# A change to a kernel

A Trainium2 kernel in raw Bass. Each change is traced through the code before it is run; then its result is given, and at the end why.

## The inputs

From the reference program:

~~~python
kernel_name = 'mk_vit_tower_d1_tok_img768_r4_4915f4'
~~~

The reference program's inputs, by name, type and shape:

~~~text
x: float32 [4, 3, 64, 64]
L0_tok_W0: float32 [64, 48]
L0_tok_b0: float32 [64]
L0_tok_W1: float32 [64, 192]
L0_tok_b1: float32 [64]
L0_tok_W2: float32 [64, 768]
L0_tok_b2: float32 [64]
L0_tok_Wf: float32 [192, 192]
L0_tok_bf: float32 [192]
L0_tok_idx0: int32 [4096]
L0_tok_idx1: int32 [1024]
L0_tok_idx2: int32 [256]
L0_attn_W_qkv: float32 [2304, 192]
L0_attn_W_out: float32 [192, 768]
L0_ffn_Wr: float32 [192, 8]
L0_ffn_w1: float32 [8, 192, 768]
L0_ffn_w3: float32 [8, 192, 768]
L0_ffn_w2: float32 [8, 768, 192]
L0_ffn_s1: float32 [192, 768]
L0_ffn_s3: float32 [192, 768]
L0_ffn_s2: float32 [768, 192]
~~~

## The kernel

This version passes the check below. Parts that the changes do not touch are left out, as marked.

~~~python
from contextlib import ExitStack
import numpy as np
import concourse.bass as bass
from concourse import mybir
ALU = mybir.AluOpType
ACT = mybir.ActivationFunctionType
AX = mybir.AxisListType
F32 = mybir.dt.float32
F32R = mybir.dt.float32r
I32 = mybir.dt.int32
BF16 = mybir.dt.bfloat16
P = 128
B = 4
CH = 3
GP = 16
EMB = 64
N1, C1 = 1024, 12
N2, C2 = 256, 48
X12 = 8 * B * C1 + 2 * B * C2
TOK = 256
N = B * TOK
NT = N // P
D = 192
KC = 2
TAIL = D - P
DW = P + 2 * TAIL
PLANES = 3
HEADS = 12
DH = 64
INNER = HEADS * DH
PAIRS = HEADS // 2
AHEAD = PAIRS // 2
LOGIT_GAIN = 8.0
EXPERTS = 8
FF = 768
FM = FF // P
CAP = 320
CT = (P, P, CAP - 2 * P)
SLOTS = EXPERTS * CAP
# ... lines 40 to 46 stand in the diff
LN_EPS = 1e-5
W13 = 2 * FF
def vit_tower(nc, ins, out):
    with ExitStack() as ctx:
        def sem(name):
            return ctx.enter_context(nc.semaphore(name))
        def sb(name, shape, dt=F32, where=ctx):
            return where.enter_context(nc.sbuf_tensor(name, shape, dt))
        slots_in = nc.dram_tensor("slots_in", [SLOTS, RW], F32, kind="Internal").ap()
        bank = ctx.enter_context(nc.psum_tensor("bank", [P, 8, 512], F32))
# ... lines 57 to 59 left out
        h = sb("h", [P, NT, D])
        x2_lo = sb("x2_lo", [P, KC, N], F32R)
        raw = sb("raw", [P, 2, KC * W13])
        ws = sb("ws", [P, PLANES, W13], F32R)
        we = sb("we", [P, 2, PLANES, W13], F32R)
        w2s = sb("w2s", [P, FM, D])
        w2e = sb("w2e", [P, 2, FM, D])
# ... lines 67 to 69 left out
        wr_raw = sb("wr_raw", [P, KC, EXPERTS])
        wr = sb("wr", [P, PLANES, EXPERTS], F32R)
        stats = sb("stats", [P, NT, 6])
        mv = sb("mv", [P, NT, 2])
        ve = sb("ve", [P, NT])
        hv = sb("hv", [P, NT])
        rstd = sb("rstd", [P, NT])
        nt1 = sb("nt1", [P, NT])
# ... lines 78 to 80 left out
        wq = sb("wq", [P, PLANES, 3 * INNER], F32R, early)
        wo = sb("wo", [P, PAIRS, D], F32, early)
# ... lines 83 to 93 left out
        x1p = sb("x1p", [B * C1, N1], F32, tok)
        g0 = sb("g0", [P, 2, GP, B * CH], F32, tok)
        s0 = sb("s0", [P, 2, B, GP * CH], F32, tok)
        s1g = sb("s1g", [P, B, 96], F32, tok)
# ... lines 98 to 104 left out
        wft = sb("wft", [P, 2, D], F32, tok)
        x0t = sb("x0t", [GP * CH, 2, B, P], F32, tok)
        x1t = sb("x1t", [96, 2, B, 64], F32, tok)
# ... lines 108 to 112 left out
        wq_rest = sb("wq_rest", [P, 3 * INNER], F32, tok)
        tok.close()
        xn = sb("xn", [P, 2, DW], F32, early)
        xt_hi = sb("xt_hi", [P, KC, TOK], F32R, early)
        xt_lo = sb("xt_lo", [P, KC, TOK], F32R, early)
        qs = sb("qs", [P, AHEAD, 2, TOK], F32R, early)
        ks = sb("ks", [P, AHEAD, 2, TOK], F32R, early)
        v = sb("v", [P, 2, INNER], F32, early)
# ... lines 121 to 126 left out
        x2_hi = sb("x2_hi", [P, KC, N], F32R, late)
# ... lines 128 to 148 left out
        xd_hi = sb("xd_hi", [P, KC, CAP], F32R, late)
        xd_lo = sb("xd_lo", [P, KC, CAP], F32R, late)
        ye = sb("ye", [P, 2, 3, D], F32, late)
        consts_in = sem("consts_in")
        idx_in = sem("idx_in")
        wqkv_in = sem("wqkv_in")
# ... lines 155 to 158 left out
        g0_in = [sem("g0_in_half0"), sem("g0_in_half1")]
# ... lines 160 to 178 left out
        x12_split = sem("x12_split")
        picks = sem("picks")
        picked = sem("picked")
        picked_copied = sem("picked_copied")
        turned = sem("turned")
        grouped = sem("grouped")
        grouped_0 = sem("grouped_0")
        dve = sem("dve_step")
        pe_tok = sem("pe_tok")
# ... lines 188 to 193 stand in the diff
        xt_done = sem("xt_done")
        xt_hi_ready = sem("xt_hi_ready")
        xt_lo_ready = sem("xt_lo_ready")
        proj_done = sem("proj_done")
        q_hi_ready = sem("q_hi_ready")
        k_hi_ready = sem("k_hi_ready")
        q_ready = sem("q_ready")
        k_ready = sem("k_ready")
# ... lines 202 to 252 left out
        BY_MATMUL = GP // 2
        BY_DMA = GP - BY_MATMUL
# ... lines 255 to 258 left out
        spread = early_ws[:, 0:BY_MATMUL * P]
        hot = early_ws[:, 1024:1024 + 2 * BY_MATMUL * P].rearrange("p (c n) -> p c n", c=2)
# ... lines 261 to 264 left out
        fine_mask = early_w2s[:, 768:768 + BY_MATMUL * FINE]
        fine_no = early_w2s[:, 896:896 + FINE]
        coarse, whole, fine = (early_w2s[:, 912 + i * BY_MATMUL:912 + (i + 1) * BY_MATMUL] for i in range(3))
        coarse_int = early_w2s[:, 936:936 + BY_MATMUL].bitcast(I32)
        wq_raw = (w2e[:].rearrange("p a m d -> p (a m d)"), wq_rest[:])
        STEPS = ["t2", "o2", "i2_0", "i2_1", "t1", "t0_0", "o1", "a_0", "t0_1a", "a_1a", "t0_1b", "a_1b"]
        STEP = {s: i + 1 for i, s in enumerate(STEPS)}
        FUSED_AT = (((2, 0), (2, 1), (3, 0), (3, 1)), ((6, 0), (1, 0), (3, 0), (3, 1)))
# ... lines 273 to 276 left out
        MSTEPS = [(c, m) for c in range(N // SHARED_CHUNK) for m in range(FM)]
# ... lines 278 to 291 left out
        def _(sp):
            sp.dma_start(idx0[:], ins["idx0"]).then_inc(idx_in, 16)
            sp.dma_start(idx12[:], ins["idx12"].broadcast_to((P, N1 + N2))).then_inc(idx12_in, 16)
            sp.dma_start(patch_no[:], ins["patch_no"]).then_inc(idx12_in, 16)
            sp.dma_start(x12[:], ins["x12"]).then_inc(x12_in, 16)
            sp.dma_start(x0_raw, ins["x0"].rearrange("(p j) c -> p (j c)", p=P)).then_inc(x0_in, 16)
            for dst, src in ((ident, "ident"), (w2t, "w2t"), (w1t, "w1t"), (w0t, "w0t"), (i1m, "i1m"), (i2m, "i2m"),
                             (bcat, "bcat"), (wft, "wft"), (tri, "tri"), (iota8, "iota8"), (token_no, "token_no"),
                             (trash_no, "trash_no")):
                sp.dma_start(dst[:], ins[src]).then_inc(consts_in, 16)
# ... lines 302 to 307 stand in the diff
            sp.wait_ge(scattered, 16 * 2 * NT)
            def load_slots(e, par):
                full = slots_in[bass.ds(e * CAP, 2 * P), :].rearrange("(t p) d -> p t d", p=P)
                sp.dma_start(xd[:, par, 0:2, :], full).then_inc(xd_in[par], 16)
                sp.dma_start(xd[0:CT[2], par, 2, :], slots_in[bass.ds(e * CAP + 2 * P, CT[2]), :]).then_inc(xd_in[par], 16)
            def load_up(e, par):
                sp.wait_ge(raw_split, e + 2)
                sp.dma_start(raw[:, 1 - par], ins["w13"][bass.ds(e + 2, 1)].rearrange("o p c -> (o p) c")).then_inc(raw_in[1 - par], 16)
            def load_down(e, par):
                sp.wait_ge(ye_done, 3 * e + 3)
                sp.dma_start(w2e[:, par], ins["w2"][bass.ds(e + 2, 1)].rearrange("o p m d -> (o p) m d")).then_inc(w2e_in[par], 16)
            load_slots(0, 0)
            load_slots(1, 1)
            for t in range(NT):
                sp.wait_ge(ys_read, t + 1)
                sp.dma_start(out[t * P:(t + 1) * P], h[:, t]).then_inc(out_base, 16)
            load_up(0, 0)
            sp.wait_ge(places_kept, 1)
# ... lines 326 to 328 left out
            sp.wait_ge(places_kept, 2)
            load_slots(3, 1)
            with sp.Fori(1, EXPERTS // 2 - 1) as ee:
                for par in range(2):
# ... lines 333 to 335 left out
                    sp.wait_ge(places_kept, e + 1)
# ... lines 337 to 339 left out
        def _(pool):
            nc.gpsimd.memset(empty[:], 0.0).then_inc(empty_ready, 1)
            pool.wait_ge(idx_in, 16)
            for half in range(2):
                for g in range(BY_DMA if half else GP):
                    c = half * GP + g
                    nc.gpsimd.indirect_dma_start(out=g0[:, half, g, :], out_offset=None, in_=ins["x0"],
                                                 in_offset=bass.IndirectOffsetOnAxis(ap=idx0[:, c:c + 1], axis=0)).then_inc(g0_in[half], 16)
            def hi_piece(n, dst, q):
                w = KC * W13 // HI_PIECES
                cols = slice(q * w, (q + 1) * w)
                x = nc.gpsimd.tensor_scalar(dst[:, 0:2].rearrange("p c n -> p (c n)")[:, cols], raw[:, n % 2, cols], 1.0, 0.0, ALU.mult, ALU.add)
                if q == HI_PIECES - 1:
                    x.then_inc(pool_hi, 1)
            def lo_piece(n, dst, q):
                w = W13 // LO_PIECES
                cols = slice(q * w, (q + 1) * w)
                if q == 0:
                    pool.wait_ge(pool_hi, n + 1)
                x = nc.gpsimd.tensor_tensor(dst[:, 2, cols], raw[:, n % 2, cols], dst[:, 0, cols].bitcast(F32), ALU.subtract)
                if q == LO_PIECES - 1:
                    x.then_inc(pool_lo, 1)
            def tail_piece(n, dst, q):
                w = W13 // LO_PIECES
                cols = slice(q * w, (q + 1) * w)
                if q == 0:
                    pool.wait_ge(pool_lo, n + 1)
                x = nc.gpsimd.tensor_tensor(dst[TAIL:P, 1, cols], raw[TAIL:P, n % 2, W13 + q * w:W13 + (q + 1) * w],
                                            dst[TAIL:P, 1, cols].bitcast(F32), ALU.subtract)
# ... lines 369 to 385 left out
            pieces = [(raw[:, 0, q * W13 // 2:(q + 1) * W13 // 2], ins["w13"][1][:, q * W13 // 2:(q + 1) * W13 // 2], second_raw_in)
                      for q in range(2 * KC)]
# ... lines 388 to 390 left out
            pieces += [(out[TRASH:TRASH + CAP].rearrange("(p r) d -> p r d", r=INIT_ROWS), empty[0:CAP // INIT_ROWS, :, 0:D], trash_zeroed)]
# ... lines 392 to 402 left out
            pool.wait_ge(second_raw_in, 16 * 2 * KC)
# ... lines 404 to 419 left out
            def add_rows(e, par, before=None):
                if before is not None:
                    pool.wait_ge(added[1 - par], before)
                for i, s in enumerate(YE_ORDER):
# ... lines 424 to 428 left out
                    nc.gpsimd.indirect_dma_start(out=out, out_offset=bass.IndirectOffsetOnAxis(ap=wn[0:rows, par, s, 1:2].bitcast(I32), axis=0),
                                                 in_=ye[0:rows, par, s, :], in_offset=None,
                                                 compute_op=ALU.add).then_inc(added[par], 16)
            def next_hi(e, par, landed):
# ... lines 433 to 435 left out
                nc.gpsimd.tensor_scalar(we[:, par, 0:2].rearrange("p c n -> p (c n)"), raw[:, 1 - par], 1.0, 0.0, ALU.mult, ALU.add).then_inc(pool_hi, 1)
# ... lines 437 to 451 left out
        def _(pe):
# ... lines 453 to 467 left out
            for q in range(2):
                for i, part in enumerate((x12_lo, x12_hi)):
                    for k in range(2):
                        at = 8 * B * C1 + (k * B + 2 * q) * C2
# ... lines 472 to 474 left out
            def pick_1(pieces):
                for k in pieces:
                    pe.wait_ge(picks, k + 2)
                    for half in range(2):
                        for i, part in enumerate((x12_lo, x12_hi)):
                            t = mm(bank[0:B * C1, 4 + half, :], part[:, k * B * C1:(k + 1) * B * C1],
# ... lines 481 to 483 left out
            def keep_busy(n):
                for _ in range(n):
                    mm(bank[:, 7, :], x12_hi[:, 0:P], x12_hi[:, 0:512], start=True, stop=True)
# ... lines 487 to 493 left out
            t.then_inc(turned, 1)
            pick_1(range(3, 5))
            pe.wait_ge(grouped, 1)
# ... lines 497 to 508 left out
            def pick_0(u):
                pe.wait_ge(hot_ready, u // 2 + 1)
                for i in range(2):
                    g = 2 * u + i
                    terms = [(c, part) for part in (x0_lo, x0_hi) for c in range(2)]
                    for n, (c, part) in enumerate(terms):
                        t = mm(bank[:, UNIT_BANK[u], i * XC:(i + 1) * XC], hot[:, c, g * P:(g + 1) * P], part[:, c * XC:(c + 1) * XC],
                               start=(n == 0), stop=(n == 3))
                t.then_inc(units_done, 1)
# ... lines 518 to 520 left out
            for half in range(2):
                pe.wait_ge(picked_copied, 2 + half)
                for j in range(4 * half, 4 * half + 4):
                    t = nc.tensor.transpose(bank[:, 0, j * B * C1:(j + 1) * B * C1], x1p[:, j * P:(j + 1) * P], ident[0:B * C1, 0:B * C1])
            t.then_inc(turned, 1)
            pe.wait_ge(x0_split, 2)
            pick_0(0)
            pe.wait_ge(grouped, 2)
            for b in range(B):
                t = nc.tensor.transpose(bank[0:96, 1, b * P:(b + 1) * P], s1g[:, b], ident[:])
            t.then_inc(pe_tok, 1)
            pe.wait_ge(tok_copied, STEP["i2_1"])
            pick_0(1)
# ... lines 534 to 541 left out
            def fuse(half, images):
                for b in images:
                    bk, place = FUSED_AT[half][b]
                    dst = bank[:, bk, place * D:(place + 1) * D]
                    mm(dst, cat_a[:, half, b], wft[:, 0], start=True, stop=False)
                    t = mm(dst, cat_b[:, half, b], wft[0:EMB + 1, 1], start=False, stop=True)
                t.then_inc(fused, 1)
            def spread_level_1(half):
                for q in range(2):
                    t = mm(bank[EMB:P, 4 + half, q * TOK:(q + 1) * TOK], o1s[:, q], i1m[:, half], start=True, stop=True)
# ... lines 552 to 557 stand in the diff
                for c in range(2):
# ... lines 559 to 565 stand in the diff
            pick_0(3)
            spread_level_1(1)
# ... lines 568 to 574 stand in the diff
            level_0(1, 0, 1, "t0_1a").then_inc(pe_tok, 1)
            keep_busy(1)
# ... lines 577 to 583 stand in the diff
                pe.wait_ge(xn_ready, b + 1)
                for c in range(KC):
                    for half in range(2):
                        t = nc.tensor.transpose(bank[:, 6, c * TOK + half * P:c * TOK + (half + 1) * P],
                                                xn[:, half, c * P:(c + 1) * P], ident[:])
                t.then_inc(xt_done, 1)
            def project(col, bk=4):
                product(bank[:, bk, 0:TOK], wq[:, :, col:col + P], xt_hi, xt_lo).then_inc(proj_done, 1)
            def project_first():
                dst, w = bank[:, 4, 0:TOK], wq[:, :, 0:P]
# ... lines 594 to 605 left out
            def project_k(b, p):
                pe.wait_ge(q_ready, PAIRS * b + p + 1)
                project(INNER + p * P)
            def project_ahead(p):
# ... lines 610 to 614 left out
                project(INNER + p * P, 5)
            def project_v(side, sh, bk):
                cols = slice(2 * INNER + side * (INNER // 2), 2 * INNER + (side + 1) * (INNER // 2))
                rows = slice(sh * P, (sh + 1) * P)
                product_by_token(bank[:, bk, 0:INNER // 2], xt_hi[:, :, rows], xt_lo[:, :, rows], wq[:, :, cols]).then_inc(vproj_done, 1)
            def scores(b, p, first=False):
# ... lines 621 to 625 left out
                for half in range(2):
                    cols = slice(half * P, (half + 1) * P)
                    for i, (q_part, k_part) in enumerate(((1, 0), (0, 1), (0, 0))):
                        for side in range(2):
                            rows = slice(side * DH, (side + 1) * DH)
                            t = mm(bank[:, (2 * p + side) % 3, half * TOK:(half + 1) * TOK], qs[rows, at, q_part, cols], ks[rows, at, k_part],
                                   start=(i == 0), stop=(i == 2))
                            if half == 1 and i == 2:
                                t.then_inc(scores_done[side], 1)
# ... lines 635 to 644 left out
            def values(b, p):
# ... lines 646 to 652 left out
                for sh in range(2):
                    for side in range(2):
                        hd = 2 * p + side
                        t = mm(bank[side * DH:(side + 1) * DH, 5, 0:TOK], v[:, sh, hd * DH:(hd + 1) * DH], prob_t[:, hd % 4, sh],
# ... lines 657 to 659 left out
            def project_out(b, half, bk):
                pe.wait_ge(o_ready, PAIRS * b + PAIRS)
                project_out_part(half, bk, range(PAIRS)).then_inc(oproj_done, 1)
            turn_x(0)
            pe.wait_ge(tok_copied, STEP["a_1b"])
            fuse(1, (1,))
            pe.wait_ge(wq_hi_ready, 2)
            def logits(tiles):
                for t in tiles:
                    rows = slice(t * P, (t + 1) * P)
                    x = product_by_token(bank[:, 0, t * EXPERTS:(t + 1) * EXPERTS], x2_hi[:, :, rows], x2_lo[:, :, rows], wr)
                return x
            pe.wait_ge(wq_split, 1)
# ... lines 673 to 680 left out
            pe.wait_ge(h_in, 3)
            fuse(1, (2, 3))
            project_ahead(2)
            pe.wait_ge(h_in, 5)
            turn_probs(0, 0)
            def image(b, last, first=False):
                for hd in range(HEADS):
# ... lines 688 to 706 left out
                    if hd == 3:
                        pe.wait_ge(v_ready, 4 * b + 1)
                        if first:
                            pe.wait_ge(wq_split, 4)
# ... lines 711 to 745 left out
            def project_out_part(half, bk, pairs):
                for p in pairs:
                    t = mm(bank[:, bk, 0:D], ot[:, p, half * P:(half + 1) * P], wo[:, p], start=(p == 0), stop=(p == PAIRS - 1))
                return t
            def turn_x2(q):
# ... lines 751 to 757 left out
                for c in range(KC):
# ... lines 759 to 762 left out
            pe.wait_ge(wq_split, 3)
# ... lines 764 to 767 left out
            def hidden(n, weights, m, x_hi, x_lo, cols, w):
# ... lines 769 to 771 left out
                for half in range(2):
                    at = half * FF + m * P
                    product(bank[:, pair + half, 0:w], weights[:, :, at:at + P], x_hi[:, :, cols],
                            x_lo[:, :, cols]).then_inc(up_done if half else gate_done, 1)
            def shared_part(n, half):
                c, m = MSTEPS[n]
                cols = slice(c * SHARED_CHUNK, (c + 1) * SHARED_CHUNK)
# ... lines 779 to 790 left out
                product(bank[:, up_bank(n) if half else gate_bank(n), :], ws[:, :, at:at + P], x2_hi[:, :, cols],
                        x2_lo[:, :, cols]).then_inc(up_done if half else gate_done, 1)
# ... lines 793 to 829 left out
            def shared_out(t, bk):
                for m in range(FM):
                    x = mm(bank[:, bk, 0:D], hs[:, m, t * P:(t + 1) * P], w2s[:, m], start=(m == 0), stop=(m == FM - 1))
# ... lines 833 to 873 left out
            def turn_slots(e, par, first=False):
# ... lines 875 to 877 left out
                for c in range(KC):
# ... lines 879 to 882 left out
            def expert(e, par, last):
                pe.wait_ge(xd_lo_ready, e + 1)
                pe.wait_ge(raw_split, e + 2)
                for m in range(FM):
                    hidden(len(MSTEPS) + FM * e + m, we[:, par], m, xd_hi, xd_lo, slice(0, CAP), CAP)
# ... lines 888 to 896 left out
                for i, s in enumerate(YE_ORDER):
# ... lines 898 to 902 left out
                    bk = 2 + (3 * par + i) % 2
                    for m in range(FM):
                        if rows == P:
                            t = mm(bank[:, bk, 0:D], he[:, m, s * P:(s + 1) * P], w2e[:, par, m],
                                   start=(m == 0), stop=(m == FM - 1))
                        else:
                            for half in range(2):
                                t = mm(bank[half * rows:(half + 1) * rows, bk, 0:D // 2], he[:, m, s * P:s * P + rows],
                                       w2e[:, par, m, half * (D // 2):(half + 1) * (D // 2)],
# ... lines 912 to 930 left out
        def _(sc):
            fn = nc.scalar.activation
            def copied(step, *ops):
                sc.wait_ge(pe_tok, STEP[step])
                for x in ops:
                    last = x()
                last.then_inc(tok_copied, 1)
            def grouped_rows(dst, src, g):
                return fn(dst.rearrange("p b (g c) -> p g b c", g=g), src.rearrange("p (g b c) -> p g b c", g=g, b=dst.shape[1]), ACT.Copy)
            def copy_picked(half):
                sc.wait_ge(picked, 2 + half)
                fn(x1p[:, half * 512:(half + 1) * 512], bank[0:B * C1, 4 + half, :], ACT.Copy).then_inc(picked_copied, 1)
            sc.wait_ge(picked, 1)
            fn(x2p[:].rearrange("p q n -> p (q n)"), bank[0:2 * C2, 6, :], ACT.Copy).then_inc(picked_copied, 1)
            sc.wait_ge(turned, 1)
            for q in range(2):
                x = grouped_rows(s2g[:, 2 * q:2 * q + 2], bank[:, 7, q * 4 * C2:(q + 1) * 4 * C2], 2)
            x.then_inc(grouped, 1)
            copied("t2", lambda: fn(x2t[:].rearrange("p g b t -> p b g t"), bank[0:96, 0, :].rearrange("p (b g t) -> p b g t", b=B, g=8), ACT.Copy))
            copied("o2", lambda: fn(o2s[:], bank[0:EMB, 2, 0:EMB], ACT.Copy))
            sc.wait_ge(consts_in, 16 * 12)
            for half in range(2):
                copy_picked(half)
# ... lines 954 to 965 stand in the diff
                copied(step, lambda: fn(cat_a[:, half, first:end].rearrange("p b t -> p (b t)"), bank[:, 4 + half, first * P:end * P],
                                        ACT.Identity, bias=bcat[:, 0:1]))
            def copy_h(n, half, b, images):
                bk, place = FUSED_AT[half][b]
                sc.wait_ge(fused, n)
                fn(h[:].rearrange("p (b i) d -> p i b d", i=2)[:, half, b:b + images],
# ... lines 972 to 986 stand in the diff
                fn(xt_hi[:].rearrange("p c t -> p (c t)"), bank[:, 6, :], ACT.Copy).then_inc(xt_hi_ready, 1)
            def hi_part(b, p, n, dst, scale, done):
                sc.wait_ge(proj_done, HEADS * b + n)
                if not (isinstance(b, int) and b == 0 and p < AHEAD):
                    for side in range(2):
                        sc.wait_ge(scores_done[side], PAIRS * b + p - AHEAD + 1)
                fn(dst, bank[:, proj_bank(b, p, n), 0:TOK], ACT.Copy, scale=scale).then_inc(done, 1)
            def copy_q(b, p):
# ... lines 995 to 997 left out
            def copy_v(n, side, sh, bk):
                sc.wait_ge(vproj_done, n)
                fn(v[:, sh, side * (INNER // 2):(side + 1) * (INNER // 2)], bank[:, bk, 0:INNER // 2], ACT.Copy).then_inc(v_ready, 1)
            def exps(b, hd):
                sc.wait_ge(max_ready, HEADS * b + hd + 1)
                at = hd % 3
                for half in range(2):
                    last = fn(prob[:, at, half], bank[:, at, half * TOK:(half + 1) * TOK], ACT.Exp,
                              bias=negmax[:, at, half:half + 1], accum_out=rowsum[:, at, half:half + 1])
                last.then_inc(exp_done, 1)
            def copy_probs(b, hd):
                u = HEADS * b + hd
                sc.wait_ge(pt_done, u + 1)
                if hd >= 4:
                    sc.wait_ge(pv_done, u - 2 - hd % 2)
                fn(prob_t[:, hd % 4].rearrange("p s t -> p (s t)"), bank[:, 3, :], ACT.Copy).then_inc(pt_ready, 1)
            def copy_o(b, p):
                sc.wait_ge(pv_done, HEADS * b + 2 * p + 2)
                fn(ot[:, p], bank[:, 5, 0:TOK], ACT.Copy).then_inc(o_ready, 1)
            copy_x(0)
            copy_h(4, 1, 1, 1)
# ... lines 1019 to 1027 left out
            copy_h(5, 1, 2, 2)
# ... lines 1029 to 1031 left out
            def image(b, last):
                for hd in range(HEADS):
# ... lines 1034 to 1045 left out
                    if hd == 2 * AHEAD - 1 and not last:
                        sc.wait_ge(proj_done, HEADS * (b + 1))
# ... lines 1048 to 1054 left out
                    if hd == 9 and not last:
                        sc.wait_ge(pv_done, HEADS * b + HEADS // 2)
# ... lines 1057 to 1065 left out
            def copy_x2(q):
                sc.wait_ge(x2t_done, q + 1)
                fn(x2_hi[:, :, q * TOK:(q + 1) * TOK], bank[:, X2_BANK[q], :].rearrange("p (c t) -> p c t", c=KC), ACT.Copy).then_inc(x2_hi_ready, 1)
            with sc.Fori(0, B - 1) as b:
                image(b, False)
            image(B - 1, True)
            def silu(n, m, w):
                sc.wait_ge(gate_done, n + 1)
                if not (isinstance(n, int) and n < 2):
                    sc.wait_ge(hid_ready, n - 1)
                bk = gate_bank(n) if isinstance(n, int) and n < len(MSTEPS) else 4 + 2 * (m % 2)
                fn(gate[:, m % 2, 0:w], bank[:, bk, 0:w], ACT.Silu).then_inc(gate_ready, 1)
            silu(0, MSTEPS[0][1], SHARED_CHUNK)
            copy_x2(3)
            sc.wait_ge(lsh_ready, 1)
            fn(big[1][:], big[0][:], ACT.Exp).then_inc(ex_ready, 1)
            for n in range(1, NGAP):
                silu(n, MSTEPS[n][1], SHARED_CHUNK)
            sc.wait_ge(late_zeroed, 4)
            sc.wait_ge(sct_done, 1)
            fn(sc_t[0:EW], bank[0:EW, 0:2, :].rearrange("p a c -> p (a c)"), ACT.Copy).then_inc(sct_copied, 1)
            sc.wait_ge(sct_done, 2)
            fn(oh_t[0:EW, 0], bank[0:EW, 2:4, :].rearrange("p a c -> p (a c)"), ACT.Copy).then_inc(sct_copied, 1)
            fn(noh[:], oh[:, :, :, 0:EXPERTS], ACT.Copy, scale=-1.0).then_inc(noh_ready, 1)
            sc.wait_ge(sct_done, 3)
            fn(oh_t[0:EW, 1], bank[0:EW, 0:2, :].rearrange("p a c -> p (a c)"), ACT.Copy).then_inc(sct_copied, 1)
            for n in range(NGAP, len(MSTEPS)):
                silu(n, MSTEPS[n][1], SHARED_CHUNK)
                if n == NGAP:
                    sc.wait_ge(xn2_ready, NT)
                    fn(xs[:, 1, :, 0:DW], xs[:, 0, :, 0:DW], ACT.Copy).then_inc(xs1_ready, 1)
            def split_slots(e):
                sc.wait_ge(xdt_done, e + 1)
                fn(xd_hi[:], bank[:, 0:KC, 0:CAP], ACT.Copy).then_inc(xd_hi_ready, 1)
            def copy_out(e, par, stored=None):
                if stored is not None:
                    sc.wait_ge(added[par], stored)
                for i, s in enumerate(YE_ORDER):
                    rows = CT[s]
                    sc.wait_ge(ye_done, 3 * e + i + 1)
                    cols = D if rows == P else D // 2
                    fn(ye[0:rows, par, s, 0:cols], bank[0:rows, 2 + (3 * par + i) % 2, 0:cols], ACT.Copy,
# ... lines 1108 to 1117 left out
            with sc.Fori(1, EXPERTS // 2 - 1) as ee:
# ... lines 1119 to 1123 left out
        def _(vec):
            ts, tt, stt = nc.vector.tensor_scalar, nc.vector.tensor_tensor, nc.vector.scalar_tensor_tensor
# ... lines 1126 to 1128 left out
            def step(x):
                x.then_inc(dve, 1)
                steps[0] += 1
                vec.wait_ge(dve, offset[0] + steps[0])
# ... lines 1133 to 1135 left out
            tt(x12_lo[:], x12[:], x12_hi[:].bitcast(F32), ALU.subtract).then_inc(x12_split, 1)
            vec.wait_ge(idx12_in, 32)
            for k in range(2):
                x = ts(onehot[:, N1 * 8 + k * N2:N1 * 8 + (k + 1) * N2], idx12[:, N1:], patch_no[:, 8 + k:9 + k], None, ALU.is_equal)
            x.then_inc(picks, 1)
            for k in range(8):
                ts(onehot[:, k * N1:(k + 1) * N1], idx12[:, 0:N1], patch_no[:, k:k + 1], None, ALU.is_equal).then_inc(picks, 1)
            nc.vector.memset(cat_b[EMB:EMB + 1].rearrange("p h b t -> p (h b t)"), 1.0)
            def split_lo(src, dst, cols, signal):
                tt(dst[:, 2, cols], src[:, 0, cols], dst[:, 0, cols].bitcast(F32), ALU.subtract)
                tt(dst[TAIL:P, 1, cols], src[TAIL:P, 1, cols], dst[TAIL:P, 1, cols].bitcast(F32), ALU.subtract).then_inc(signal, 1)
            vec.wait_ge(wr_in, 16)
            nc.vector.tensor_copy(wr[:, 0:KC], wr_raw[:]).then_inc(wr_split, 1)
            vec.wait_ge(wr_split, 1)
            split_lo(wr_raw, wr, slice(0, EXPERTS), wr_split)
            vec.wait_ge(empty_ready, 1)
# ... lines 1152 to 1163 stand in the diff
                nc.vector.memset(all_ones.bitcast(F32), 1.0)
                ts(whole, places, 1.0, None, ALU.mult)
                ts(fine_no[:, 0:EXPERTS], iota8[:, 0], 0.0, None, ALU.add)
                ts(fine_no[:, EXPERTS:FINE], iota8[:, 0], float(EXPERTS), None, ALU.add)
                step(ts(coarse_int, places, 4, None, ALU.arith_shift_right))
                step(ts(coarse, coarse_int, 1.0, None, ALU.mult))
                for g in range(BY_MATMUL):
                    x = ts(spread[:, g * P:(g + 1) * P], ident[:], coarse[:, g:g + 1], None, ALU.mult)
                    if g % 4 == 3:
                        x.then_inc(rows_ready, 1)
                step(stt(fine, coarse, -float(FINE), whole, ALU.mult, ALU.add))
                tt(fine_mask.rearrange("p (g j) -> p g j", j=FINE), fine_no.unsqueeze(1).to_broadcast([P, BY_MATMUL, FINE]),
                   fine.unsqueeze(2).to_broadcast([P, BY_MATMUL, FINE]), ALU.is_equal).then_inc(x0_split, 1)
                vec.wait_ge(x0_in, 16)
                step(nc.vector.tensor_copy(x0_hi, x0_raw))
                tt(x0_lo, x0_raw, x0_hi.bitcast(F32), ALU.subtract).then_inc(x0_split, 1)
            def heat(i):
                vec.wait_ge(rows_spread, i + 1)
                for c in range(2):
                    x = ts(hot[:, c, i * 512:(i + 1) * 512], bank[:, 1 + 2 * i, :], patch_no[:, 8 + c:9 + c], None, ALU.is_equal)
                x.then_inc(hot_ready, 1)
            def pick_fine(u):
                vec.wait_ge(x0_split, 2)
                vec.wait_ge(units_done, u + 1)
                if u:
                    vec.wait_ge(units_picked, u)
                step(tt(masked.rearrange("p (n c) -> p n c", c=B * CH), bank[:, UNIT_BANK[u], 0:2 * XC].rearrange("p (n c) -> p n c", c=B * CH),
                        fine_mask[:, 2 * u * FINE:2 * (u + 1) * FINE].unsqueeze(2).to_broadcast([P, 2 * FINE, B * CH]), ALU.mult))
                nc.vector.tensor_reduce(g0[:, 1, BY_DMA + 2 * u:BY_DMA + 2 * u + 2], masked.rearrange("p (i j c) -> p i c j", i=2, c=B * CH),
                                        AX.X, ALU.add).then_inc(units_picked, 1)
            def regroup(half):
                if half:
                    vec.wait_ge(units_picked, BY_MATMUL // 2)
                vec.wait_ge(g0_in[half], 16 * (BY_DMA if half else GP))
                nc.vector.tensor_copy(s0[:, half].rearrange("p b (g c) -> p b g c", g=GP),
# ... lines 1199 to 1210 stand in the diff
            def aggregate(t):
                return lambda: nc.vector.bn_aggr(mv2[:, t], stats2[:, t])
            def settle():
                vec.wait_ge(dve, offset[0] + steps[0])
            def tick(n=1):
                for _ in range(n):
                    if chain:
                        settle()
                        chain.pop(0)().then_inc(dve, 1)
                        steps[0] += 1
            def run(fs):
                for f in fs:
                    step(f())
            spread_places()
# ... lines 1225 to 1239 stand in the diff
                    t = 2 * b + half
                    m = mv[:, bass.ds(t, 1), 0]
                    r = rstd[:, bass.ds(t, 1)]
                    for to, cols in ((slice(0, D), slice(0, D)), (slice(D, DW), slice(P, D))):
                        x = ts(xn[:, half, to], h[:, bass.ds(t, 1), cols].rearrange("p o d -> p (o d)"), m, r, ALU.subtract, ALU.mult)
                x.then_inc(xn_ready, 1)
            def rest_x(b):
                vec.wait_ge(xt_hi_ready, b + 1)
                tt(xt_lo[:].rearrange("p c t -> p (c t)"), bank[:, 6, :], xt_hi[:].rearrange("p c t -> p (c t)").bitcast(F32),
                   ALU.subtract).then_inc(xt_lo_ready, 1)
            def rest_q(b, p):
                at = p % AHEAD
                vec.wait_ge(q_hi_ready, PAIRS * b + p + 1)
                stt(qs[:, at, 1], bank[:, 4, 0:TOK], LOGIT_GAIN, qs[:, at, 0].bitcast(F32), ALU.mult, ALU.subtract).then_inc(q_ready, 1)
            def rest_k(b, p):
                at = p % AHEAD
                vec.wait_ge(k_hi_ready, PAIRS * b + p + 1)
                tt(ks[:, at, 1], bank[:, proj_bank(b, p, 2), 0:TOK], ks[:, at, 0].bitcast(F32), ALU.subtract).then_inc(k_ready, 1)
            def head_max(b, hd):
                vec.wait_ge(scores_done[hd % 2], PAIRS * b + hd // 2 + 1)
                nc.vector.tensor_reduce(negmax[:, hd % 3], bank[:, hd % 3, :].rearrange("p (h s) -> p h s", h=2), AX.X, ALU.max,
                                        negate=True).then_inc(max_ready, 1)
            def head_norm(b, hd):
                vec.wait_ge(exp_done, HEADS * b + hd + 1)
                at = hd % 3
                step(nc.vector.reciprocal(rinv[:, at], rowsum[:, at]))
                for half in range(2):
                    x = ts(prob[:, at, half], prob[:, at, half], rinv[:, at, half:half + 1], None, ALU.mult)
                x.then_inc(norm_done, 1)
            normalize(0)
            rest_x(0)
            split_wq(1, slice(0, 1))
            rest_q(0, 0)
            rest_k(0, 0)
            split_wq(1, slice(1, 2))
            head_max(0, 0)
            head_max(0, 1)
            rest_q(0, 1)
            rest_k(0, 1)
            head_norm(0, 0)
# ... lines 1280 to 1283 left out
            split_wq(1, slice(2, 3))
            def add_heads(b, half, bk):
# ... lines 1286 to 1288 left out
                tt(ht, bank[:, bk, 0:D], ht, ALU.add).then_inc(resid_done, 1)
                vec.wait_ge(resid_done, 2 * b + half + 1)
                step(nc.vector.bn_stats(st, ht))
            def image(b, last, first=False):
                if first:
                    vec.wait_ge(h_in, 5)
                    for t in (2, 3):
                        chain.extend(moments_of(t))
                    chain.extend(inv_std(mv, 2, 2))
                    others = [f for t in range(4, NT) for f in moments_of(t)] + inv_std(mv, 4, NT - 4)
# ... lines 1299 to 1347 left out
            def normalize_2(t):
                ts(xs[:, 0, t, 0:D], h[:, t], mv2[:, t, 0:1], rstd[:, t:t + 1], ALU.subtract, ALU.mult)
                ts(xs[:, 0, t, D:DW], h[:, t, P:D], mv2[:, t, 0:1], rstd[:, t:t + 1], ALU.subtract, ALU.mult).then_inc(xn2_ready, 1)
            def rest_x2(q):
                vec.wait_ge(x2_hi_ready, q + 1)
                cols = slice(q * TOK, (q + 1) * TOK)
                tt(x2_lo[:, :, cols], bank[:, X2_BANK[q], :].rearrange("p (c t) -> p c t", c=KC), x2_hi[:, :, cols].bitcast(F32),
                   ALU.subtract).then_inc(x2_lo_ready, 1)
# ... lines 1356 to 1364 left out
            for t in (NT - 2, NT - 1):
                step(nc.vector.bn_aggr(mv2[:, t], stats2[:, t]))
            run(inv_std(mv2, NT - 2, 2))
# ... lines 1368 to 1371 left out
            def mul_hidden(n, m, dst, w):
                vec.wait_ge(gate_ready, n + 1)
                vec.wait_ge(up_done, n + 1)
                bk = up_bank(n) if isinstance(n, int) and n < len(MSTEPS) else 5 + 2 * (m % 2)
                tt(dst, gate[:, m % 2, 0:w], bank[:, bk, 0:w], ALU.mult).then_inc(hid_ready, 1)
# ... lines 1377 to 1386 left out
            for t in range(NT):
                x = nc.vector.memset(rk[:, t, :, EXPERTS + 2:EXPERTS + 3], float(t * P - N))
            step(x)
# ... lines 1390 to 1396 left out
            step(nc.vector.tensor_reduce(m1, lg, AX.X, ALU.max))
            tt(ls, lg, wide(m1), ALU.subtract).then_inc(lsh_ready, 1)
            vec.wait_ge(ex_ready, 1)
            ex = big[1][:]
            step(nc.vector.tensor_reduce(s1, ex, AX.X, ALU.add))
            step(nc.vector.reciprocal(r1, s1))
            step(tt(pr, ex, wide(r1), ALU.mult))
            def choose(k, vals, top, idx):
                step(nc.vector.tensor_reduce(top, vals, AX.X, ALU.max))
                step(tt(key, vals, wide(top), ALU.is_lt))
                step(stt(key, key, float(EXPERTS), iota8[:], ALU.mult, ALU.add))
                step(nc.vector.tensor_reduce(idx, key, AX.X, ALU.min))
                tt(oh[:, k, :, 32:EW], iota8[:], wide(idx), ALU.is_equal)
                step(tt(chosen[k], iota8[:], wide(idx), ALU.is_equal))
# ... lines 1411 to 1413 left out
            step(stt(pr, chosen[0], -2.0, pr, ALU.mult, ALU.add))
            choose(1, pr, p2, i2)
            shared_mul()
            step(tt(tmp, p1, p2, ALU.add))
            step(ts(tmp, tmp, 1e-9, None, ALU.max))
            step(nc.vector.reciprocal(r1, tmp))
            step(tt(xs[:, 0, :, DW], p1, r1, ALU.mult))
            step(tt(xs[:, 1, :, DW], p2, r1, ALU.mult))
            step(tt(ls, chosen[0], wide(xs[:, 0, :, DW]), ALU.mult))
            step(tt(key, chosen[1], wide(xs[:, 1, :, DW]), ALU.mult))
            step(tt(ls, ls, key, ALU.add))
            step(tt(tmp8, chosen[0], chosen[1], ALU.add))
            stt(score[:, :, 32:EW], tmp8, -1.0, ls, ALU.add, ALU.add)
            stt(score[:, :, 0:EXPERTS], tmp8, -1.0, ls, ALU.add, ALU.add).then_inc(topk_ready, 1)
            vec.wait_ge(topk_ready, 1)
            step(ts(base[:, 0], i1, float(CAP), None, ALU.mult))
            step(ts(base[:, 1], i2, float(CAP), None, ALU.mult))
# ... lines 1431 to 1433 left out
            tt(sc_t[32:EW], bank[32:EW, 0:2, :].rearrange("p a c -> p (a c)"), sc_t[32:EW].bitcast(F32),
               ALU.subtract).then_inc(sc_lo_ready, 1)
            def add_shared(t, bk):
                vec.wait_ge(ys_done, t + 1)
                tt(h[:, t], bank[:, bk, 0:D], h[:, t], ALU.add).then_inc(ys_read, 1)
            def find_slots(t):
                a, b = t, t + 1
                if t:
                    vec.wait_ge(wins_counted, t)
                    ahead = bank[:, COUNT_BANK[t], t * EXPERTS:b * EXPERTS]
                    tt(rk[:, t, :, 0:EXPERTS], oh[:, :, t, 0:EXPERTS], ahead.unsqueeze(1).to_broadcast([P, 2, EXPERTS]),
                       ALU.mult).then_inc(count_read, 1)
                    vec.wait_ge(count_read, t)
                vec.wait_ge(rank_read, 2 * b)
                to = (slice(None), slice(None), slice(a, b))
                step(nc.vector.tensor_reduce(rank[to].rearrange("p k t -> p t k"), rk[:, a:b], AX.X, ALU.add, negate=True))
                ts(drop[to], rank[to], float(CAP), DROPPED, ALU.is_ge, ALU.mult).then_inc(dve, 1)
                steps[0] += 1
                step(tt(rank[to], rank[to], base[to], ALU.add))
                tt(slot[to], drop[to], rank[to], ALU.max).then_inc(slot_ready, 1)
# ... lines 1454 to 1468 left out
            def rest_slots(e):
                vec.wait_ge(xd_hi_ready, e + 1)
                tt(xd_lo[:], bank[:, 0:KC, 0:CAP], xd_hi[:].bitcast(F32), ALU.subtract).then_inc(xd_lo_ready, 1)
# ... lines 1472 to 1476 left out
            def next_lo(e, par, m):
                w = W13 // (FM // 2)
                cols = slice(m // 2 * w, (m // 2 + 1) * w)
# ... lines 1480 to 1488 left out
            def other_half(e, par, stored):
# ... lines 1490 to 1492 left out
                ts(ye[0:CT[2], par, 2, D // 2:D], bank[CT[2]:2 * CT[2], 2 + (3 * par) % 2, 0:D // 2], wn[0:CT[2], par, 2, 0:1], None,
                   ALU.mult).then_inc(ye_half_copied, 1)
# ... lines 1495 to 1529 left out
def _layout(x, W0, b0, W1, b1, W2, b2, Wf, bf, idx0, idx1, idx2, Wqkv, Wout, Wr, w1, w3, w2, s1, s3, s2):
# ... lines 1531 to 1538 left out
    place = np.arange(P, dtype=np.float32)[:, None]
# ... lines 1540 to 1592 left out
~~~

## The check

Each version is built for the chip and then run in the instruction-level simulator with its race detector on. The run must end, and the outputs must be finite and agree with the reference within bounds. A version can fail by a data race, a semaphore race, a deadlock, NaN or inf, wrong values, a read of memory that it has not written, or a refusal by the build. The simulator fills memory that was never written with NaN and refuses most reads of bytes that still belong to an earlier tile.

## Change 1, to the kernel above

~~~diff
--- before.py
+++ after.py
@@ -40,7 +40,8 @@
 DROPPED = 8192.0
 SHARED_CHUNK = 512
 EW = 32 + EXPERTS
-RSQRT_START = float(0x5F3759DF)
+RSQRT_START = float(0x5F1FFFF9)
+RSQRT_SLOPE, RSQRT_OFFSET = -0.26397, 0.6307
 RW = DW + 2
 INIT_ROWS = 5
 TRASH = N
@@ -188,6 +189,7 @@
         tok_copied = sem("tok_copied")
         fused = sem("fused")
         h_in = sem("h_in")
+        moments_1 = sem("moments_1")
         wq_hi_ready = sem("wq_hi_ready")
         wq_split = sem("wq_split")
         xn_ready = sem("xn_ready")
@@ -302,6 +304,7 @@
             sp.dma_start(wr_raw[:], ins["wr"]).then_inc(wr_in, 16)
             for c in range(KC):
                 sp.dma_start(wq_raw[c], ins["wqkv"][:, c * 3 * INNER:(c + 1) * 3 * INNER]).then_inc(wqkv_in, 16)
+            sp.wait_ge(g0_in[1], 16 * BY_DMA)
             sp.dma_start(wo[:], ins["wo"]).then_inc(wo_in, 16)
             sp.dma_start(raw[:, 0], ins["w13"][EXPERTS]).then_inc(first_raw_in[0], 16)
             sp.dma_start(raw[:, 1], ins["w13"][0]).then_inc(first_raw_in[1], 16)
@@ -552,6 +555,7 @@
                 return t
             pe.wait_ge(grouped_0, 1)
             turn_half(0, 0, B)
+            pick_0(2)
             pe.wait_ge(tok_copied, STEP["t1"])
             pe.wait_ge(hot_ready, 2)
             for q in range(2):
@@ -559,7 +563,6 @@
                     t = mm(bank[:, 3, q * EMB:(q + 1) * EMB], x1t[:, c, 2 * q:2 * q + 2].rearrange("p b t -> p (b t)"), w1t[:, c],
                            start=(c == 0), stop=(c == 1))
             t.then_inc(pe_tok, 1)
-            pick_0(2)
             level_0(0, 0, B, "t0_0")
             pe.wait_ge(tok_copied, STEP["o1"])
             spread_level_1(0).then_inc(pe_tok, 1)
@@ -568,7 +571,9 @@
             pe.wait_ge(tok_copied, STEP["a_0"])
             pe.wait_ge(units_picked, 1)
             fuse(0, (0, 1))
+            fuse(0, (2, 3))
             pe.wait_ge(units_picked, 4)
+            keep_busy(1)
             pe.wait_ge(grouped_0, 2)
             turn_half(1, 0, 1)
             keep_busy(1)
@@ -577,7 +582,6 @@
             pe.wait_ge(tok_copied, STEP["a_1a"])
             fuse(1, (0,))
             turn_half(1, 1, B)
-            fuse(0, (2, 3))
             level_0(1, 1, B, "t0_1b").then_inc(pe_tok, 1)
             keep_busy(8)
             def turn_x(b):
@@ -954,12 +958,13 @@
             for half in range(2):
                 copied(f"i2_{half}", lambda: fn(cat_b[0:EMB, half].rearrange("p b t -> p (b t)"), bank[0:EMB, 6 + half, :],
                                                 ACT.Identity, bias=bcat[0:EMB, 1:2]))
-            sc.wait_ge(turned, 2)
-            grouped_rows(s1g[:], bank[:, 0, 0:8 * B * C1], 8).then_inc(grouped, 1)
-            copied("t1", lambda: fn(x1t[:].rearrange("p c b t -> p b c t"), bank[0:96, 1, :].rearrange("p (b c t) -> p b c t", b=B, c=2), ACT.Copy))
             def copy_wq(c):
                 sc.wait_ge(wqkv_in, 16 * KC)
                 fn(wq[:, c], wq_raw[c], ACT.Copy).then_inc(wq_hi_ready, 1)
+            sc.wait_ge(turned, 2)
+            grouped_rows(s1g[:], bank[:, 0, 0:8 * B * C1], 8).then_inc(grouped, 1)
+            copy_wq(0)
+            copied("t1", lambda: fn(x1t[:].rearrange("p c b t -> p b c t"), bank[0:96, 1, :].rearrange("p (b c t) -> p b c t", b=B, c=2), ACT.Copy))
             def copy_half(step, half, first, end):
                 copied(step, lambda: fn(x0t[:, half, first:end].rearrange("p b t -> p (b t)"), bank[0:GP * CH, half, first * P:end * P], ACT.Copy))
             def copy_level_0(step, half, first, end):
@@ -972,15 +977,15 @@
                    bank[:, bk, place * D:(place + images) * D].rearrange("p (b d) -> p b d", b=images), ACT.Copy).then_inc(h_in, 1)
             copy_half("t0_0", 0, 0, B)
             copied("o1", lambda: fn(o1s[:].rearrange("p q e -> p (q e)"), bank[:, 3, 0:2 * EMB], ACT.Copy))
-            copy_wq(0)
+            copy_wq(1)
             copy_level_0("a_0", 0, 0, B)
-            copy_wq(1)
             copy_h(1, 0, 0, 2)
+            copy_h(2, 0, 2, 2)
             copy_half("t0_1a", 1, 0, 1)
             copy_level_0("a_1a", 1, 0, 1)
-            copy_h(2, 1, 0, 1)
             copy_half("t0_1b", 1, 1, B)
-            copy_h(3, 0, 2, 2)
+            sc.wait_ge(moments_1, 1)
+            copy_h(3, 1, 0, 1)
             copy_level_0("a_1b", 1, 1, B)
             def copy_x(b):
                 sc.wait_ge(xt_done, b + 1)
@@ -1152,12 +1157,19 @@
             vec.wait_ge(consts_in, 16 * 12)
             ts(tri[:], tri[:], -1.0, None, ALU.mult)
             nc.vector.tensor_copy(empty[:, :, DW + 1].bitcast(I32), trash_no[:]).then_inc(empty_ready, 1)
+            def wq_cols(x, side, kinds):
+                return x.rearrange("p (j n) -> p j n", j=3)[:, kinds, side * (INNER // 2):(side + 1) * (INNER // 2)]
+            def split_wq_0(side, kinds):
+                vec.wait_ge(wqkv_in, 16 * KC)
+                vec.wait_ge(wq_hi_ready, 1)
+                tt(wq_cols(wq[:, 2], side, kinds), wq_cols(wq_raw[0], side, kinds), wq_cols(wq[:, 0].bitcast(F32), side, kinds), ALU.subtract)
+            def split_wq_1(side, kinds):
+                vec.wait_ge(wq_hi_ready, KC)
+                tt(wq_cols(wq[TAIL:P, 1], side, kinds), wq_cols(wq_raw[1][TAIL:P], side, kinds),
+                   wq_cols(wq[TAIL:P, 1].bitcast(F32), side, kinds), ALU.subtract).then_inc(wq_split, 1)
             def split_wq(side, kinds):
-                half = slice(side * (INNER // 2), (side + 1) * (INNER // 2))
-                def cols(x):
-                    return x.rearrange("p (j n) -> p j n", j=3)[:, kinds, half]
-                tt(cols(wq[:, 2]), cols(wq_raw[0]), cols(wq[:, 0].bitcast(F32)), ALU.subtract)
-                tt(cols(wq[TAIL:P, 1]), cols(wq_raw[1][TAIL:P]), cols(wq[TAIL:P, 1].bitcast(F32)), ALU.subtract).then_inc(wq_split, 1)
+                split_wq_0(side, kinds)
+                split_wq_1(side, kinds)
             def spread_places():
                 places = idx0[:, GP + BY_DMA:2 * GP]
                 vec.wait_ge(idx_in, 16)
@@ -1199,12 +1211,17 @@
                                       g0[:, half].rearrange("p g (b c) -> p b g c", b=B)).then_inc(grouped_0, 1)
             def inv_std(m, a, n):
                 cols = slice(a, a + n)
-                var, y, t, half_v = ve[:, cols], rstd[:, cols], nt1[:, cols], hv[:, cols]
-                newton = [lambda: tt(t, y, y, ALU.mult), lambda: tt(t, t, half_v, ALU.mult), lambda: stt(y, t, 1.5, y, ALU.add, ALU.mult)]
+                var, y, t, q = ve[:, cols], rstd[:, cols], nt1[:, cols], hv[:, cols]
                 return [lambda: ts(var, m[:, cols, 1], LN_EPS, None, ALU.add),
                         lambda: ts(y.bitcast(I32), var.bitcast(I32), 1, None, ALU.arith_shift_right),
                         lambda: ts(y.bitcast(I32), y.bitcast(I32), -1.0, RSQRT_START, ALU.mult, ALU.add),
-                        lambda: ts(half_v, var, -0.5, None, ALU.mult)] + 3 * newton
+                        lambda: tt(t, y, y, ALU.mult),
+                        lambda: stt(t, t, RSQRT_SLOPE, var, ALU.mult, ALU.mult),
+                        lambda: stt(y, t, RSQRT_OFFSET, y, ALU.add, ALU.mult),
+                        lambda: tt(t, y, y, ALU.mult),
+                        lambda: stt(t, t, -64 / 9, var, ALU.mult, ALU.mult),
+                        lambda: stt(q, t, 10 / 3, t, ALU.add, ALU.mult),
+                        lambda: stt(y, q, 5.0, y, ALU.add, ALU.mult)]
             def moments_of(t):
                 return [lambda: nc.vector.bn_stats(stats[:, t], h[:, t]),
                         lambda: nc.vector.bn_aggr(mv[:, t], stats[:, t])]
@@ -1225,15 +1242,21 @@
             for i in range(2):
                 heat(i)
             regroup(0)
-            for u in range(BY_MATMUL // 2):
-                pick_fine(u)
+            pick_fine(0)
+            pick_fine(1)
+            split_wq_0(0, slice(0, 3))
+            pick_fine(2)
+            split_wq_1(0, slice(0, 3))
+            pick_fine(3)
             regroup(1)
-            vec.wait_ge(wqkv_in, 16 * KC)
-            vec.wait_ge(wq_hi_ready, KC)
-            split_wq(0, slice(0, 3))
-            for half in range(2):
-                vec.wait_ge(h_in, half + 1)
-                run(moments_of(half))
+            vec.wait_ge(h_in, 1)
+            run(moments_of(0))
+            vec.wait_ge(fused, 3)
+            bk, place = FUSED_AT[1][0]
+            x = nc.vector.bn_stats(stats[:, 1], bank[:, bk, place * D:(place + 1) * D])
+            x.then_inc(moments_1, 1)
+            vec.wait_ge(moments_1, 1)
+            step(nc.vector.bn_aggr(mv[:, 1], stats[:, 1]))
             run(inv_std(mv, 0, 2))
             def normalize(b):
                 for half in range(2):
~~~

### Trace

1. Hunks in order.
 - Constants: `RSQRT_START` changes; slope and offset are added.
 - New semaphore `moments_1`.
 - SP: `sp.wait_ge(g0_in[1], 16 * BY_DMA)` before the `wo` and `raw` loads.
 - PE: `pick_0(2)` moves before the `t1` wait (bank `UNIT_BANK[2]`).
 - PE: `fuse(0, (2, 3))` (bank 3) moves up to follow `fuse(0, (0, 1))`; one more `keep_busy(1)` (bank 7).
 - ScalarE: `copy_wq(0)` moves before `t1`, `copy_wq(1)` before `a_0`; the `copy_h` order changes, with a wait on `moments_1`.
 - VectorE: `split_wq` is cut in two; `inv_std` gets a new iteration.
 - VectorE: the tile 1 moments are taken from PSUM bank 6 instead of `h[:, 1]`; the two `h_in` waits become one, plus `fused` 3.

2. SP wait. `BY_DMA` = 16 - 8 = 8, so the value is 128. Pool issues 8 gathers for half 1, each adding 16, total 128, so only full completion satisfies it. Pool needs only `idx_in`, which SP issues first, and the gathers read `ins["x0"]`. There is no cycle, and the `wqkv` loads precede the wait.

3. New reciprocal root. Are the numbers right? With t = -(64/9)·y²·var, q = (t + 10/3)·t, and y becomes (q + 5)·y. Put u = (64/9)·y²·var: q + 5 = (15 - 10u + 3u²)/3. With z = 8y/3, the result is z·(15 - 10u + 3u²)/8, the third-order step for 1/sqrt(var). The first stage, (0.6307 - 0.26397·y²·var)·y, delivers y carrying the factor 3/8, since 0.6307·8/3 = 1.6819 and 0.26397·8/3 = 0.7039, the known pair for the magic 0x5F1FFFF9. `hv` serves as q, written before it is read. Each list entry goes through `step`, or through `tick`, which settles first. Values hold.

4. `fused` and `h_in` counts. The PE order is now (0; 0,1) = 1, (0; 2,3) = 2, (1; 0) = 3, (1; 1) = 4, (1; 2,3) = 5. ScalarE has `copy_h(1, 0, 0, 2)`, `copy_h(2, 0, 2, 2)`, `copy_h(3, 1, 0, 1)`, `copy_h(4, 1, 1, 1)`, `copy_h(5, 1, 2, 2)`. These agree. PE's `pe.wait_ge(h_in, 3)` before `fuse(1, (2, 3))` covers the reading of bank 3 by `copy_h(2, ...)`.

5. `fuse(0, (2, 3))` moved up. Bank 3 held the `o1` product, and `pe.wait_ge(tok_copied, STEP["o1"])` precedes `spread_level_1(0)`, so that reader has finished. `cat_a` half 0 is covered by the `a_0` wait for all B images. Whether `UNIT_BANK[3]` is bank 3, or `UNIT_BANK[2]` conflicts with the pending `t1` copy of bank 1, lies in left-out lines and stays undecided. The added `keep_busy(1)` comes after `units_picked` 4, so any unit held in bank 7 has been read.

6. `wq` splits. `split_wq_0` waits on `wqkv_in` 32 and `wq_hi_ready` 1; ScalarE increments that after `copy_wq(0)` wrote `wq[:, 0]`, which is all it reads besides `wq_raw[0]`. `split_wq_1` waits for 2 before reading `wq[TAIL:P, 1]`. Can this deadlock? `copy_wq(1)` follows `t0_0` and `o1` on ScalarE. `t0_0` needs `turn_half(0, 0, B)`, which needs `grouped_0` 1 from `regroup(0)`, placed before the splits. `o1` needs `t1` products and `pick_0(2)`, needing `hot_ready` 2, also earlier on VectorE. PE does not need `units_picked` before those steps. `split_wq_1` therefore ends, and `pick_fine(3)` follows with `pick_0(3)` already able to run. No cycle in the printed lines.

7. Moments of tile 1. `vec.wait_ge(fused, 3)` covers `fuse(1, (0,))`, whose place is `FUSED_AT[1][0]` = (6, 0), bank 6 columns 0:192. `bn_stats` reads these and raises `moments_1`; ScalarE waits for it before copying the same bank, so the two engines do not read it together, as the Trainium skill's PSUM page requires (even reads against reads collide there). `bn_aggr` then waits on `moments_1` 1, so `stats[:, 1]` has landed.

8. What went with the removed waits? The old loop waited `h_in` 1 and 2; the second was for `copy_h(2, 1, 0, 1)`, the write of `h[:, 1]`. That write is now `copy_h(3, 1, 0, 1)`: view `(b i)`, half 1, b 0, so tile 2·0 + 1 = 1. Which VectorE line now waits `h_in` 3 before using `h[:, 1]`? The statistics no longer use it. `normalize(0)` does:
 - half 0: t = 0, reads `h[:, 0]`, covered by `h_in` 1.
 - half 1: t = 1, `ts(xn[:, half, to], h[:, bass.ds(t, 1), cols]...)` reads `h[:, 1]`, columns 0:192 and then 128:192.
 The body from `def normalize(b)` to `x.then_inc(xn_ready, 1)` is printed and holds no wait. Between `moments_1` and the call stand `step(bn_aggr)`, `run(inv_std(mv, 0, 2))` (waits on `dve` only), and function definitions. `normalize(0)` follows the definition of `head_norm` directly.

9. Could another edge order it? ScalarE issues `sc.wait_ge(moments_1, 1)`, then `copy_h(3, 1, 0, 1)`, which ends in `h_in` 3. VectorE's next foreign waits are in `rest_x(0)`, on `xt_hi_ready`, after `normalize(0)`. `dve` is raised by VectorE alone. `fused` 3 is PE completing, before the copy, not after. So the edge runs only from VectorE's `bn_stats` to the ScalarE write, and both engines then proceed independently. The Trainium skill's architecture page has engines run in parallel, synchronising only through semaphores; nothing orders write against read here.

10. Does timing hide it? VectorE runs `bn_aggr` and ten small serialised steps while ScalarE may still be in `copy_half("t0_1b", ...)`, which itself waits for PE's `turn_half(1, 1, B)`. Either order is possible. If the read came first, unwritten `h` would be met, but the missing order exists on every schedule.

11. Later users: `image(0)` with `first` waits `h_in` 5, covering tiles 2 and up; only tile 1 in `normalize(0)` lost its wait. Forecast: a data race on `h[:, 1]` between the ScalarE copy and the VectorE normalisation. It ranks above the undecided unit banks of step 5 because it is certain from printed lines; an early read of NaN would be a symptom of the same fault.

Verdict before the run: it fails with a data race (chance of passing: 4 in 100).

### Result

The version failed with a data race.

~~~text
RaceCondition: Single-core race (core 0)
READ(h) without proper synchronization with prior op WRITE(h) which is Activation instruction #22, but this READ is only synchronized with Activation instructions through #20.
Prior Instruction I-2948 : ACT Activation wait:S[fused]>=3 out=[dt.float32@h_set+192:[[1536, 128], [1, 192]]] in=[dt.float32@bank_set+3072:[[4096, 128], [1, 192]], 0, 1, 0] func=ActivationFunctionType.Copy  update:S[h_in]++1
Current Instruction I-3699 : DVE TensorScalarPtr out=[dt.float32@xn_set+256:[[512, 128], [1, 192]]] in=[dt.float32@h_set+192:[[1536, 128], [1, 192]], dt.float32@mv_set+2:[[16, 128], [2, 1]], dt.float32@rstd_set+1:[[8, 128], [1, 1]]] op0=AluOpType.subtract reverse0=False op1=AluOpType.mult reverse1=False apply_transpose=False is_tensor_scalar_addr=False is_scalar_tensor_tensor=False is_tensor_tensor_scan=False negate_second_output=False 
~~~

## Trying a fix

Steps 8 and 9 found this fault: `I-2948` is `copy_h(3, 1, 0, 1)`, Activation #22, writing `h_set+192`; `I-3699` is the half 1 read in `normalize(0)`, ordered only through #20. A `vec.wait_ge(h_in, 3)` before `normalize(0)` supplies the edge and keeps the early PSUM moments.

~~~diff
--- before.py
+++ after.py
@@ -1290,4 +1290,5 @@
                     x = ts(prob[:, at, half], prob[:, at, half], rinv[:, at, half:half + 1], None, ALU.mult)
                 x.then_inc(norm_done, 1)
+            vec.wait_ge(h_in, 3)
             normalize(0)
             rest_x(0)
~~~

ScalarE raises `h_in` to 3 only after `h[:, 1]` is written, so the read is ordered. The same edge, through `xn_ready`, puts the bank 6 copy before `turn_x(0)`. That copy needs `moments_1`, raised earlier on VectorE, and PE work that does not need `xn_ready`, so no cycle appears in printed lines. The main remaining risk is the moved matmuls against unit banks in left-out lines, which the first race could have hidden. Chance of passing: 88 in 100.

The patched version passed the check.

The passing run confirms that one wait closes the reported race and that no second fault shows behind it; the patched version was not run on a chip. It cures the fault: the third `h_in` increment is the write that the read needs, and the early PSUM moments stay. VectorE gives up starting tile 0's normalisation before that copy; a wait placed inside `normalize`, before the half 1 read only, would leave it free.

## Why change 1 failed

The rule, from the architecture page of the Trainium skill, is that engines run in parallel and only semaphores order them. Before the change, the second trip of `vec.wait_ge(h_in, half + 1)` stood ahead of the tile 1 statistics and, through VectorE's program order, of every later read of `h[:, 1]`. A chip (not run) could read tile 1 before it is written, so the harm is real.

The trace in hindsight. Steps 8 and 9 decided it. Step 11's "only tile 1 in `normalize(0)` lost its wait" is too narrow. `turn_x(0)` overwrites bank 6 after `xn_ready` 1, and with no `h_in` 3 behind that signal, nothing in the printed lines orders those PE writes after the read of bank 6 by `copy_h(3, 1, 0, 1)`: PE's last wait on ScalarE there, for `t0_1b`, ends before that copy. The same added wait restores that edge too, as the forecast of the try says. The recount agrees with steps 2, 3 and 4: 16·8 = 128, q + 5 = (15 - 10u + 3u²)/3, and `fused` and `h_in` 1 to 5. Step 5 left `UNIT_BANK` open because its lines are left out; the patched version passed, so the simulator met no fault in those banks or in the reordered `wq` splits. That settles nothing for a chip. Step 10's timing is a possibility that no run shows.

To carry over. When a statistic is moved to an earlier source and its wait goes with it, look for every later access that relied on the same wait, on that engine or on another engine behind a signal it raises afterwards: here the normalisation of tile 1, and PE's overwrite of bank 6 behind `xn_ready`.
